# A change to a kernel

A Trainium2 kernel in Tile for eight cores. Each change is traced through the code before it is run; then its result is given, and at the end why.

## The reference

~~~python
import numpy as np
import jax
import jax.numpy as jnp
def _softmax(x, axis=-1):
    return jax.nn.softmax(x, axis=axis)
def _gelu(x):
    return jax.nn.gelu(x, approximate=True)
def _silu(x):
    return jax.nn.silu(x)
def _sigmoid(x):
    return jax.nn.sigmoid(x)
def _layernorm(x, axis=-1, eps=1e-05):
    m = jnp.mean(x, axis=axis, keepdims=True)
    v = jnp.var(x, axis=axis, keepdims=True)
    return (x - m) / jnp.sqrt(v + eps)
def _scatter_add(tgt, idx, src, axis=0):
    return tgt.at[idx].add(src)
def _segment_sum(src, seg, n):
    return jax.ops.segment_sum(src, seg, n)
kernel_name = 'mk_seq_postln_d1_jaxref_r8_39df27'
def setup_float32(seed: int=0):
    np.random.seed(seed)
    _w = jnp.asarray
    def _L0_attn_setup():
        import jax, jax.numpy as jnp
        import numpy as np
        D_MODEL = 128
        NUM_HEADS = 16
        D_K = D_MODEL // NUM_HEADS
        ROPE_THETA = 10000.0
        def _apply_rope(t):
            S, dk = (t.shape[-2], t.shape[-1])
            inv_freq = 1.0 / ROPE_THETA ** (jnp.arange(0, dk, 2) / dk)
            angles = jnp.outer(jnp.arange(S), inv_freq)
            cos = jnp.repeat(jnp.cos(angles), 2, axis=-1).astype(t.dtype)
            sin = jnp.repeat(jnp.sin(angles), 2, axis=-1).astype(t.dtype)
            t_even = t[..., 0::2]
            t_odd = t[..., 1::2]
            t_rot = jnp.stack([-t_odd, t_even], axis=-1).reshape(t.shape)
            return t * cos + t_rot * sin
        key = jax.random.key(0)
        kx, kq, kk, kv, ko = jax.random.split(key, 5)
        B, S = (4, 256)
        std = (2.0 / (D_MODEL + D_MODEL)) ** 0.5
        def w(k):
            return jax.random.truncated_normal(k, -3.0, 3.0, (D_MODEL, D_MODEL), jnp.float32) * std
        return {'x': jax.random.normal(kx, (B, S, D_MODEL), jnp.float32), 'Wq': w(kq), 'Wk': w(kk), 'Wv': w(kv), 'Wo': w(ko)}
    _L0_attn_in = _L0_attn_setup()
    def _L0_ffn_setup():
        import jax, jax.numpy as jnp
        import numpy as np
        B, S, H, E, F = (2, 256, 128, 8, 512)
        key = jax.random.key(0)
        k1, k2, k3, k4 = jax.random.split(key, 4)
        h = jax.random.normal(k1, (B, S, H), dtype=jnp.float32)
        Wr = jax.random.normal(k2, (H, E), dtype=jnp.float32) / np.sqrt(H)
        W1 = jax.random.normal(k3, (E, H, F), dtype=jnp.float32) / np.sqrt(H)
        W2 = jax.random.normal(k4, (E, F, H), dtype=jnp.float32) / np.sqrt(F)
        return {'h': h, 'Wr': Wr, 'W1': W1, 'W2': W2}
    _L0_ffn_in = _L0_ffn_setup()
    _d = {'L0_attn_x': _L0_attn_in['x'], 'L0_attn_Wq': _L0_attn_in['Wq'], 'L0_attn_Wk': _L0_attn_in['Wk'], 'L0_attn_Wv': _L0_attn_in['Wv'], 'L0_attn_Wo': _L0_attn_in['Wo'], 'L0_ffn_Wr': _L0_ffn_in['Wr'], 'L0_ffn_W1': _L0_ffn_in['W1'], 'L0_ffn_W2': _L0_ffn_in['W2']}
    _x0 = _d['L0_attn_x']
    _d['L0_attn_x'] = jax.random.normal(jax.random.fold_in(jax.random.key(0), 1), (4, 1024, 128), dtype=_x0.dtype)
    del _x0
    return _d
def reference_float32(L0_attn_x, L0_attn_Wq, L0_attn_Wk, L0_attn_Wv, L0_attn_Wo, L0_ffn_Wr, L0_ffn_W1, L0_ffn_W2):
    def _L0_attn_ref(x, Wq, Wk, Wv, Wo):
        import jax, jax.numpy as jnp
        import numpy as np
        D_MODEL = 128
        NUM_HEADS = 16
        D_K = D_MODEL // NUM_HEADS
        ROPE_THETA = 10000.0
        def _apply_rope(t):
            S, dk = (t.shape[-2], t.shape[-1])
            inv_freq = 1.0 / ROPE_THETA ** (jnp.arange(0, dk, 2) / dk)
            angles = jnp.outer(jnp.arange(S), inv_freq)
            cos = jnp.repeat(jnp.cos(angles), 2, axis=-1).astype(t.dtype)
            sin = jnp.repeat(jnp.sin(angles), 2, axis=-1).astype(t.dtype)
            t_even = t[..., 0::2]
            t_odd = t[..., 1::2]
            t_rot = jnp.stack([-t_odd, t_even], axis=-1).reshape(t.shape)
            return t * cos + t_rot * sin
        B, S, D = x.shape
        H, dk = (NUM_HEADS, D_K)
        q = jnp.einsum('bsi,io->bso', x, Wq).reshape(B, S, H, dk).swapaxes(1, 2)
        k = jnp.einsum('bsi,io->bso', x, Wk).reshape(B, S, H, dk).swapaxes(1, 2)
        v = jnp.einsum('bsi,io->bso', x, Wv).reshape(B, S, H, dk).swapaxes(1, 2)
        q = _apply_rope(q)
        k = _apply_rope(k)
        scores = jnp.einsum('bhqd,bhkd->bhqk', q, k) / dk ** 0.5
        causal = jnp.tril(jnp.ones((S, S), dtype=bool))
        scores = jnp.where(causal, scores, -jnp.inf)
        attn = jax.nn.softmax(scores, axis=-1)
        out = jnp.einsum('bhqk,bhkd->bhqd', attn, v)
        out = out.swapaxes(1, 2).reshape(B, S, D)
        return jnp.einsum('bsi,io->bso', out, Wo)
    def _L0_ffn_ref(h, Wr, W1, W2):
        import jax, jax.numpy as jnp
        import numpy as np
        B, S, H, E, F = (2, 256, 128, 8, 512)
        g = jax.nn.softmax(h @ Wr, axis=-1)
        top2_w, top2_idx = jax.lax.top_k(g, 2)
        top2_w = top2_w / jnp.sum(top2_w, axis=-1, keepdims=True)
        hid = jax.nn.relu(jnp.einsum('bsh,ehf->bsef', h, W1))
        expert_out = jnp.einsum('bsef,efh->bseh', hid, W2)
        top2_out = jnp.take_along_axis(expert_out, top2_idx[..., None], axis=2)
        return jnp.sum(top2_out * top2_w[..., None], axis=2)
    x = L0_attn_x
    x = _layernorm(x + _L0_attn_ref(x, L0_attn_Wq, L0_attn_Wk, L0_attn_Wv, L0_attn_Wo), axis=-1)
    x = _layernorm(x + _L0_ffn_ref(x, L0_ffn_Wr, L0_ffn_W1, L0_ffn_W2), axis=-1)
    return x
_drawn_inputs = setup_float32
def setup_float32(seed=0):
    import zlib
    import numpy as np
    out = dict(_drawn_inputs(seed))
    spreads = {}
    factors = {}
    for name, (base, spread) in spreads.items():
        noise = np.random.default_rng([zlib.crc32(name.encode()), seed]).standard_normal(out[name].shape)
        drawn = base * np.exp(spread * noise) if base else spread * noise
        out[name] = jnp.asarray(drawn.astype(out[name].dtype))
    for name, factor in factors.items():
        out[name] = (out[name] * factor).astype(out[name].dtype)
    return out
def setup_inputs():
    return {k: jnp.asarray(v).astype(jnp.bfloat16) for k, v in setup_float32(0).items()}
def reference(**inputs):
    out = reference_float32(**{k: v.astype(jnp.float32) for k, v in inputs.items()})
    return jax.tree.map(lambda v: v.astype(jnp.bfloat16), out)
~~~

## The kernel

This version passes the check below. Parts that the changes do not touch are left out, as marked.

~~~python
import numpy as np
import ml_dtypes
from concourse import bass, mybir
F32 = mybir.dt.float32
BF = mybir.dt.bfloat16
I32 = mybir.dt.int32
A = mybir.AluOpType
ACT = mybir.ActivationFunctionType
X = mybir.AxisListType.X
ET = mybir.EngineType
S, D, H, DK, E, F = 1024, 128, 16, 8, 8, 512
EPS = 1e-5
SC = float(1.0 / np.sqrt(DK))
BOUND = 60.0
BOUND_BITS = int(np.float32(BOUND / SC).view(np.int32))
NEG = -1e30
def input_shard_spec():
    return {"L0_attn_x": (("core_a", "core_b"), None, None)}
def _tables():
    b = ml_dtypes.bfloat16
    inv = 1.0 / 10000.0 ** (np.arange(0, DK, 2) / DK)
    ang = np.outer(np.arange(S), inv)
    cosT = np.tile(np.repeat(np.cos(ang), 2, axis=-1).T, (H, 1))
    sinT = np.tile(np.repeat(np.sin(ang), 2, axis=-1).T, (H, 1))
    both = np.stack([cosT, sinT], 1)
    ropek = both.reshape(128, 2, 4, 256).transpose(0, 2, 1, 3)
    ropeq = np.stack([both.reshape(128, 2, 4, 128, 2)[..., c].transpose(0, 2, 1, 3) for c in range(2)], 0)
    k = np.arange(128)[:, None]
    i = np.arange(64)[None, :]
    q = np.arange(128)[:, None]
    kk = np.arange(256)[None, :]
    cm = []
    for c in range(2):
        vis = 2 * i + c >= k
        cm.append(np.concatenate(
            [np.where(vis, 1.0, 0.0), np.where(vis, 0.0, NEG), np.where(2 * q + c >= kk, 0.0, NEG),
             np.eye(128) - 1.0 / 128], 1))
    hm = np.zeros((128, H))
    hm4 = np.zeros((128, 4))
    for h in range(H):
        hm[8 * h : 8 * h + 8, h] = 1.0
        hm4[8 * h : 8 * h + 8, h % 4] = 1.0
    small = np.concatenate([np.eye(128), hm, hm4, np.zeros((128, 108))], 1)
    return ropek.astype(b), ropeq.astype(b), np.stack(cm, 0).astype(b), small.astype(b)
class _Op:
    __slots__ = ("name", "opts", "deps", "after", "alloc", "frees", "cp", "succ", "tag")
    def __init__(self, name, opts, deps, alloc, frees, after):
        self.name, self.opts, self.deps, self.alloc, self.frees = name, opts, deps, alloc, frees
        self.after = after
        self.cp, self.succ = 0.0, []
class _Graph:
    P = {"boost": 0.0, "boost2": 60000.0, "actpen": 0.0, "win": 80.0, "phase": 1000.0, "YG": (1, 2, 1, 1), "defer": (2, 0, 5, 11)}
    LAT = {"PE": 190.0, "ACT": 210.0, "DVE": 130.0, "POOL": 130.0, "DMA": 0.0}
    def __init__(self, slots):
        self.ops, self.slots, self.gate = [], slots, {}
    def add(self, name, opts, deps=(), alloc=(), frees=(), after=None):
        op = _Op(name, opts, [d for d in deps if d is not None], list(alloc), list(frees), after)
        self.ops.append(op)
        return op
    def lat(self, d, eng):
        e = d.opts[0][0]
        return 10.0 if e == eng == "PE" else self.LAT[e]
    def plain(self):
        for op in self.ops:
            if op.opts[0][2]:
                op.opts[0][2]()
    def slot(self, entry, avail, fin):
        tags = [entry] if isinstance(entry, str) else [
            t for i, t in enumerate(entry) if i == 0 or self.gate[t] in fin
        ]
        tags = [t for t in tags if avail[t]]
        return min(tags, key=lambda t: min(avail[t])) if tags else None
    def run(self, free):
# ... lines 74 to 84 left out
        P = self.P
        for op in self.ops:
            if any(not isinstance(f[0], str) or f[0] in ("h", "y", "o") for f in op.frees):
                op.cp += P["boost"]
            if op.name[:2] in ("sq", "eg", "nm", "gm", "m8"):
                op.cp += P["boost2"]
        cols = {}
        free = dict(free)
        todo = list(self.ops)
        order = []
        while todo:
# ... lines 96 to 141 left out
            todo.remove(op)
            order.append((s, op, fn))
        for s, op, fn in order:
            if fn:
                fn()
        return order, max(fin.values())
def kernel(tc, ins, outs):
    nc = tc.nc
    x = ins["L0_attn_x"][0]
    ropek, ropeq, cmask, small = _tables()
    d_ropek = nc.inline_tensor(ropek, name="ropek_tab")
    d_ropeq = nc.inline_tensor(ropeq, name="ropeq_tab")
    d_cm = nc.inline_tensor(cmask, name="cm_tab")
# ... lines 155 to 161 left out
    ):
        x_sb = cp.tile([128, 4, 2, 128], BF, name="x_sb")
        xq_sb = cp.tile([128, 4, 128], BF, name="xq_sb")
        xv = x.rearrange("(t j p) d -> p t j d", t=4, j=2)
        xqv = x.rearrange("(t p c) d -> c p t d", t=4, c=2)
        smt = cp.tile([128, 256], BF, name="smt")
        cm = cp.tile([128, 512], BF, name="cm")
        wq = cp.tile([128, 128], BF, name="wq")
        wk = cp.tile([128, 128], BF, name="wk")
        wv = cp.tile([128, 128], BF, name="wv")
        wo = cp.tile([128, 128], BF, name="wo")
        wr = cp.tile([128, E], BF, name="wr")
        wrf = cp.tile([128, E], F32, name="wrf")
        tab = cp.tile([128, 4, 2, 384], BF, name="tab")
        w1 = cp.tile([128, E, 512], BF, name="w1")
        w2 = cp.tile([128, E, 4, 128], BF, name="w2")
        idb = smt[:, 0:128]
        hms = smt[:, 128:144]
        hm4 = smt[:, 144:148]
        mask01 = cm[:, 0:64]
        negm = cm[:, 64:128]
        ngq = cm[:, 128:384]
        cen = cm[:, 384:512]
        nhalf = cp.tile([128, 1], F32, name="nhalf")
        scr = cp.tile([128, 1], F32, name="scr")
        k4 = [cp.tile([128, 4, 256], BF, name=f"k4_{t}") for t in range(4)]
        q4 = [cp.tile([128, 4, 128], BF, name=f"q4_{t}") for t in range(4)]
        vaug = cp.tile([128, 8, H, 9], BF, name="vaug")
        pz = [cp.tile([128, 8, 128], BF, name=f"pz{i}") for i in range(4)]
        wqr = cp.tile([128, 128], BF, name="wqr")
        wkr = cp.tile([128, 128], BF, name="wkr")
        hmt = cp.tile([128, 4, 128], BF, name="hmt")
        wom = cp.tile([128, 1], F32, name="wom")
        woc = cp.tile([128, 128], F32, name="woc")
        woh = cp.tile([128, 128], BF, name="woh")
        wol = cp.tile([128, 128], BF, name="wol")
        xT = [cp.tile([128, 384], BF, name=f"xT{t}") for t in range(4)]
        kq = [cp.tile([128, 384], BF, name=f"kq{t}") for t in range(4)]
        am = cp.tile([128, 4, 3], F32, name="am")
        flag = cp.tile([1, 1], F32, name="flag")
        ot = [cp.tile([128, 128], BF, name=f"ot{t}") for t in range(4)]
        every = [cp.tile([128, 8, 128], BF, name=f"every{t}") for t in range(4)]
        with tc.manual_schedule(engines={ET.PE, ET.Activation, ET.DVE, ET.Pool, ET.SP}):
# ... lines 205 to 213 left out
            def xq_load(sl):
                nc.sync.dma_start(
                    out=xq_sb[:, sl], in_=xqv[bass.ds(csp, 1), :, sl, :].rearrange("o p t d -> p (o t) d")
                )
            def tabq_load(sl):
                nc.sync.dma_start(
                    out=tab[:, sl, :, 256:384],
                    in_=d_ropeq[bass.ds(csp, 1), :, sl, :, :].rearrange("o p t s n -> p (o t) s n"),
                )
# ... lines 223 to 236 left out
            P = _Graph.P
            f2s = [None] * 4
            def post(g, t, po_t, dep):
                st = {}
                def s1a():
                    st["rc"] = wp.tile([128, H, 1], F32, name="rc")
                    nc.vector.reciprocal(st["rc"][:], po_t()[:, :, 8:9])
                def s1b():
                    st["on"] = wp.tile([128, H, 8], BF, name="on")
                    nc.vector.tensor_tensor(
                        st["on"][:], po_t()[:, :, 0:8], st["rc"][:].broadcast_to([128, H, 8]), A.mult
                    )
                def s2a():
                    st["pt"] = psH.tile([128, 128], BF, name="pt", tag="h")
                    nc.tensor.transpose(st["pt"][:], st["on"][:].rearrange("p h d -> p (h d)"), idb)
                def cpy(dst, src, sl, eng, dt=BF):
                    def go():
                        st[dst] = wp.tile([128, 128], dt, name=dst)
                        if eng == "ACT":
                            nc.scalar.activation(st[dst][:], st[src][:, sl], ACT.Copy)
                        else:
                            nc.vector.tensor_copy(st[dst][:], st[src][:, sl])
                    return go
                lo, hi = slice(0, 128), slice(128, 256)
                xqT = xT[t][:, 256:384]
                def s3():
                    yy = st["yy"] = psH.tile([128, 256], F32, name="yy", tag="h")
                    nc.tensor.matmul(yy[:, lo], woh[:], st["onT"][:], start=True, stop=False)
                    nc.tensor.matmul(yy[:, lo], wol[:], st["onT"][:], start=False, stop=False)
                    nc.tensor.matmul(yy[:, lo], cen, xqT, start=False, stop=True)
                    nc.tensor.matmul(yy[:, hi], st["onT"][:], woh[:], start=True, stop=False)
                    nc.tensor.matmul(yy[:, hi], st["onT"][:], wol[:], start=False, stop=False)
                    nc.tensor.matmul(yy[:, hi], xqT, cen, start=False, stop=True)
                def small(nm, fn, w=1):
                    def go():
                        st[nm] = wp.tile([128, w], F32, name=nm)
                        fn(st[nm][:])
                    return go
# ... lines 275 to 284 left out
                def yev(eng):
                    def go():
                        st["yf"] = wp.tile([128, 256], F32, name="yf")
                        if eng == "ACT":
                            nc.scalar.activation(st["yf"][:], st["yy"][:], ACT.Copy)
                        else:
                            nc.vector.tensor_copy(st["yf"][:], st["yy"][:])
                    return go
                def sq():
                    jk = wp.tile([128, 128], BF, name="jk")
                    st["ss"] = wp.tile([128, 1], F32, name="ss")
                    nc.vector.scalar_tensor_tensor(
                        jk[:], st["yf"][:, hi], 1.0, st["yf"][:, hi], A.mult, A.mult, accum_out=st["ss"][:]
                    )
                hf = yc = g.add(f"yf{t}", [("ACT", 264, yev("ACT")), ("DVE", 331, yev("DVE"))], [yy, hb], frees=fr)
                def s6():
                    st["pl"] = psH.tile([128, E], F32, name="pl", tag="h")
                    nc.tensor.matmul(st["pl"][:], st["yf"][:, lo], wrf[:], start=True, stop=True)
                def s6d():
                    st["gm"] = wp.tile([128, E], F32, name="gm")
                    st["den"] = wp.tile([128, 1], F32, name="den")
                    nc.vector.scalar_tensor_tensor(
                        st["gm"][:], st["pl"][:], st["m8"][:, 1:2], st["eg"][:], A.is_ge, A.mult,
                        accum_out=st["den"][:],
                    )
                def setacc(o):
                    nc.vector.tensor_scalar(o, st["gm"][:], st["rd"][:], None, A.mult)
                    st["acc"] = st["yf"][:, hi]
                d = g.add(f"sq{t}", [("DVE", 202, sq)], [yc])
                vs = g.add(f"vs{t}", [("DVE", 69, small("vs", lambda o: nc.vector.tensor_scalar(
                    o, st["ss"][:], 1.0 / 128, EPS, A.mult, A.add)))], [d])
                v2 = g.add(f"v2{t}", [("DVE", 69, small("v2", lambda o: nc.vector.tensor_scalar(
                    o, st["vs"][:], EPS, None, A.mult)))], [vs])
                rs = g.add(f"rs{t}", [("POOL", 505, small("rs", lambda o: nc.gpsimd.tensor_tensor(
                    o, st["vs"][:], nhalf[:], A.pow)))], [vs])
                pl = g.add(f"pl{t}", [("PE", 230, s6)], [hf, wrfd], alloc=["h"])
                m8 = g.add(f"m8{t}", [("DVE", 73, small("m8", lambda o: nc.vector.max(o, st["pl"][:]), 8))], [pl])
                d = g.add(f"nm{t}", [("DVE", 130, small("nm", lambda o: nc.vector.tensor_scalar(
                    o, st["m8"][:, 0:1], st["rs"][:], -1.0, A.mult, A.mult)))], [m8, rs])
# ... lines 324 to 327 left out
                G = g.add(f"G{t}", [("DVE", 130, small("G", setacc, 8))], [d, yc])
                hid = {}
                oph, opy, YG = {}, {}, P["YG"][t]
                def f1(e):
                    def go():
                        if oph[e].tag == "h":
                            hid[e] = psH.tile([128, 4, 128], F32, name="phd", tag="h")
                        else:
                            hid[e] = psS.tile([128, 8, 128], F32, name="phd2", tag="s")[:, 0:4, :]
                        w1v = w1[:, e, :].rearrange("h (p a) -> h a p", a=4)
                        for f in range(4):
                            nc.tensor.matmul(hid[e][:, f, :], w1v[:, f, :], st["h1T"][:], start=True, stop=True)
                    return go
                def rl(e, eng):
                    def go():
                        hd = wp.tile([128, 4, 128], BF, name="hd", bufs=6)
                        if eng == "ACT":
                            nc.scalar.activation(hd[:], hid[e][:, :, :], ACT.Relu)
                        else:
                            nc.vector.tensor_scalar(hd[:], hid[e][:, :, :], 0.0, None, A.max)
                        hid[e] = hd
                    return go
                def f2(e):
                    def go():
                        if e % YG == 0:
                            if opy[e // YG].tag == "h":
                                st[f"pe{e // YG}"] = psH.tile([128, 4, 128], F32, name="pe", tag="h")
                            else:
                                st[f"pe{e // YG}"] = psS.tile([128, 8, 128], F32, name="pe2", tag="s")
                        for f in range(4):
                            nc.tensor.matmul(
                                st[f"pe{e // YG}"][:, e % YG, :], hid[e][:, f, :], w2[:, e, f, :],
                                start=f == 0, stop=f == 3,
                            )
                    return go
                def f3(e):
                    def go():
                        na = wp.tile([128, 128], F32, name="na", bufs=4)
                        nc.vector.scalar_tensor_tensor(
                            na[:], st[f"pe{e // YG}"][:, e % YG, :], st["G"][:, e : e + 1], st["acc"], A.mult, A.add
                        )
                        st["acc"] = na[:]
                    return go
# ... lines 371 to 385 left out
                def bn():
                    st["bs"] = wp.tile([128, 6], F32, name="bs")
                    nc.vector.bn_stats(st["bs"][:], st["acc"])
                d = g.add(f"bn{t}", [("DVE", 200, bn)], [acc])
                d = g.add(f"ag{t}", [("DVE", 75, small("mv", lambda o: nc.vector.bn_aggr(o, st["bs"][:]), 2))], [d])
                d = g.add(f"ve{t}", [("DVE", 69, small("ve", lambda o: nc.vector.tensor_tensor(
                    o, st["mv"][:, 1:2], st["v2"][:], A.add)))], [d, v2])
                d = g.add(f"rt{t}", [("POOL", 505, small("rt", lambda o: nc.gpsimd.tensor_tensor(
                    o, st["ve"][:], nhalf[:], A.pow)))], [d])
                g.add(f"ot{t}", [("DVE", 256, lambda: nc.vector.tensor_scalar(
                    ot[t][:], st["acc"], st["mv"][:, 0:1], st["rt"][:], A.subtract, A.mult))], [d])
# ... lines 397 to 399 left out
            def dma(name, t):
                return g.add(name, [("DMA", t, None)])
# ... lines 402 to 404 left out
            dtq = [dma(f"tabq{t}", (4900, 9000, 9000, 9000)[t]) for t in range(4)]
            dsm, dwk, dwq, dwv = dma("sm", 2750), dma("wk", 3200), dma("wq", 4100), dma("wv", 4600)
            dcm, dwo, dwr = dma("cm", 9500), dma("wo", 9800), dma("wr", 10000)
            dw1, dw2 = dma("w1", 13200), dma("w2", 16500)
            k4z = [
                g.add(f"k4z{t}", [("POOL", 881, lambda t=t: nc.gpsimd.memset(k4[t][:], 0.0)),
                                  ("DVE", 332, lambda t=t: nc.vector.memset(k4[t][:], 0.0))])
                for t in range(4)
            ]
            pzz = g.add("pzz", [("POOL", 1762, lambda: [nc.gpsimd.memset(pz[i][:, :, 0:64], 0.0) for i in range(4)])])
            vone = g.add("vone", [("POOL", 565, lambda: nc.gpsimd.memset(vaug[:, :, :, 8:9], 1.0))])
            def wrot(w, wr_, d):
                def go():
                    a = w[:].rearrange("p (i two) -> p i two", two=2)
                    b = wr_[:].rearrange("p (i two) -> p i two", two=2)
                    nc.vector.tensor_scalar(b[:, :, 0:1], a[:, :, 1:2], -1.0, None, A.mult)
                    nc.vector.tensor_copy(b[:, :, 1:2], a[:, :, 0:1])
                return g.add("wrot", [("DVE", 204, go)], [d])
            ckr, cqr = wrot(wk, wkr, dwk), wrot(wq, wqr, dwq)
            hmtd = g.add("hmt", [("ACT", 478, lambda: nc.scalar.activation(
                hmt[:], hm4.unsqueeze(2).broadcast_to([128, 4, 128]), ACT.Copy))], [dsm])
            wrfd = g.add("wrf", [("DVE", 73, lambda: nc.vector.tensor_copy(wrf[:], wr[:]))], [dwr])
            def wcen():
                nc.vector.tensor_reduce(wom[:], wo[:], X, A.add)
            def wcen2():
                nc.vector.tensor_scalar(wom[:], wom[:], 1.0 / 128, None, A.mult)
# ... lines 431 to 436 left out
            def setup(t):
                def tr(lo, hi):
                    def go():
                        p = st0["pst", t, lo] = psH.tile([128, 3, 128], BF, name="pst", tag="h")
                        for c in range(lo, hi):
                            nc.tensor.transpose(p[:, c, :], x_sb[:, t, c, :] if c < 2 else xq_sb[:, t, :], idb)
                    return go
                def ev(lo, hi, eng):
                    def go():
                        o, i = xT[t][:, 128 * lo : 128 * hi], st0["pst", t, lo][:, lo:hi, :].rearrange("d c n -> d (c n)")
                        if eng == "ACT":
                            nc.scalar.activation(o, i, ACT.Copy)
                        else:
                            nc.vector.tensor_copy(o, i)
                    return go
                def pr(nm, wa, wb, lo, hi):
                    def go():
                        if t == 0 and lo == 0:
                            p = st0[nm, t, lo] = psS.tile([128, 1024], F32, name=nm, tag="s")
                        else:
                            p = st0[nm, t, lo] = psH.tile([128, 384], F32, name=nm, tag="h")
                        if lo < 2:
                            nc.tensor.matmul(p[:, 0:256], wa[:], xT[t][:, 0:256], start=True, stop=True)
                        if hi > 2:
                            nc.tensor.matmul(p[:, 256:384], wb[:], xT[t][:, 256:384], start=True, stop=True)
                    return go
                def mu(nm, tn, j, lo, hi):
                    sl = slice(128 * lo, 128 * hi)
                    def go():
                        st0[tn, t, lo] = wp.tile([128, 384], BF, name=tn, bufs=5)
                        nc.vector.tensor_tensor(
                            st0[tn, t, lo][:, sl], st0[nm, t, lo][:, sl], tab[:, t, j, sl], A.mult
                        )
                    return go
                def ad(eng, lo, hi):
                    sl = slice(128 * lo, 128 * hi)
                    def go():
                        eng.tensor_tensor(kq[t][:, sl], st0["t1", t, lo][:, sl], st0["t2", t, lo][:, sl], A.add)
                    return go
                def kc(i, eng):
                    def go():
                        r = slice(32 * i, 32 * i + 32)
                        if eng is nc.scalar:
                            eng.activation(k4[t][r, i, :], kq[t][r, 0:256], ACT.Copy)
                        else:
                            eng.tensor_copy(k4[t][r, i, :], kq[t][r, 0:256])
                    return go
                def qm(eng):
                    def go():
                        eng.tensor_tensor(
                            q4[t][:], hmt[:], kq[t][:, 256:384].unsqueeze(1).broadcast_to([128, 4, 128]), A.mult
                        )
                    return go
                def vp():
                    p = st0["psv", t] = psH.tile([128, 2, H, 8], F32, name="psv", tag="h")
                    for j in range(2):
                        nc.tensor.matmul(
                            p[:, j, :, :].rearrange("p h d -> p (h d)"),
                            xT[t][:, 128 * j : 128 * j + 128], wv[:], start=True, stop=True,
                        )
                def ve(eng):
                    def go():
                        o = vaug[:, 2 * t : 2 * t + 2, :, 0:8]
                        if eng == "ACT":
                            nc.scalar.activation(o, st0["psv", t][:], ACT.Copy)
                        else:
                            nc.vector.tensor_copy(o, st0["psv", t][:])
                    return go
                def ab():
                    nc.vector.tensor_reduce(
                        am[:, t, :], kq[t][:].rearrange("p (a n) -> p a n", a=3), X, A.max, apply_absolute_value=True
                    )
                parts = []
                for lo, hi in ([(0, 2), (2, 3)] if t == 0 else [(0, 3)]):
# ... lines 511 to 525 left out
                    parts.append((x_, g.add(f"ad{n}", [("DVE", 65 + 67 * w, ad(nc.vector, lo, hi)),
                                                       ("POOL", 288 * w, ad(nc.gpsimd, lo, hi))], [a, b])))
                xt, d = parts[0]
                dq = parts[-1][1]
                q = g.add(f"qm{t}", [("DVE", 335, qm(nc.vector)), ("POOL", 1107, qm(nc.gpsimd))], [dq, hmtd])
                d = [
                    g.add(f"kc{t}{i}", [("DVE", 135, kc(i, nc.vector)), ("POOL", 336, kc(i, nc.gpsimd)),
                                        ("ACT", 307, kc(i, nc.scalar))], [d, k4z[t]])
                    for i in range(4)
                ]
# ... lines 536 to 540 left out
            for t in range(4):
                q, ks, v, m = setup(t)
                sq.append(q), sk.append(ks), sv.append(v), sa.append(m)
            ps, pt = {}, {}
            def scores(i):
                t, kb, half = chunks[i]
                n = 512 if kb <= 2 * t else 256
                ko = 128 * (kb % 2)
                def go():
                    ps[i] = psS.tile([128, 2, 512], F32, name="ps", tag="s")
                    for j in range(2):
                        nc.tensor.matmul(
                            ps[i][:, j, 0:n], k4[kb // 2][:, 2 * half + j, ko : ko + 128],
                            q4[t][:] if n == 512 else q4[t][:, :, 64:128], start=True, stop=True,
                        )
                return go
            def expo(i):
                t, kb, half = chunks[i]
                def go():
                    if kb <= 2 * t:
                        p = ppool.tile([128, 8, 128], BF, name="p")
                        nc.scalar.activation(
                            p[:].rearrange("p h n -> p (h n)"), ps[i][:].rearrange("p g n -> p (g n)"), ACT.Exp, scale=SC
                        )
                    else:
                        p = pz[2 * (t % 2) + half]
                        nc.scalar.activation(
                            p[:, :, 64:128].rearrange("p (g h) n -> p g h n", g=2),
                            ps[i][:, :, 0:256].rearrange("p g (h n) -> p g h n", h=4), ACT.Exp, scale=SC,
                        )
                    pt[i] = p
                return go
            def mask(i, eng):
                t, kb, half = chunks[i]
                def go():
                    v = pt[i][:, :, 0:64] if kb == 2 * t else pt[i][:, :, 64:128]
                    eng.tensor_tensor(v, v, mask01.unsqueeze(1).broadcast_to([128, 8, 64]), A.mult)
                return go
            def pv(i):
                t, kb, half = chunks[i]
                def go():
                    if kb == 0 and half == 0:
                        po[t] = psH.tile([128, H, 9], F32, name="po", tag="h")
                    for j in range(8):
                        h = 8 * half + j
                        nc.tensor.matmul(
                            po[t][:, h, :], pt[i][:, j, :], vaug[:, kb, h, :],
                            start=(kb == 0 and h == 0), stop=(kb == 2 * t + 1), skip_group_check=True,
                        )
                return go
            prev, eo = None, []
            for i, (t, kb, half) in enumerate(chunks):
                full = kb <= 2 * t
                s = g.add(f"sc{i}", [("PE", 526 if full else 266, scores(i))],
                          [sq[t], *sk[kb // 2][2 * half : 2 * half + 2]], alloc=["s"])
                prev = e = g.add(f"ex{i}", [("ACT", 904 if full else 478, expo(i))], [s] + ([] if full else [pzz]),
                                 after=prev, alloc=["p" if full else "pz"], frees=[("s", i, 1)])
                eo.append(e)
            g.gate["s"] = s
            firstpv, done = None, []
            for i, (t, kb, half) in enumerate(chunks):
                pd = [eo[i]]
                full = kb <= 2 * t
                if kb >= 2 * t:
                    pd = [g.add(f"mk{i}", [("POOL", 1107, mask(i, nc.gpsimd)), ("DVE", 335, mask(i, nc.vector))],
                                [eo[i], dcm])]
                first = kb == 0 and half == 0
                p = g.add(f"pv{i}", [("PE", 200, pv(i))],
                          pd + [sv[kb // 2]] + ([eo[max(i, last[t] - P["defer"][t])]] if first else [firstpv]),
                          alloc=["h"] if first else [], frees=[("p" if full else "pz", i, 1)])
                if first:
                    firstpv = p
                done.append(p)
                if i == last[t]:
                    post(g, t, lambda t=t: po[t], [done[j] for j, c in enumerate(chunks) if c[0] == t])
            order, est = g.run({"PE": 300.0, "ACT": 3500.0, "DVE": 300.0, "POOL": 1000.0})
            print("schedule estimate", est)
        ov = outs[0].rearrange("b (t p c) d -> t p b (c d)", t=4, c=2)
# ... lines 619 to 630 left out
~~~

## The check

Each version is built for the chip and then run in the instruction-level simulator with its race detector on. The run must end, and the outputs must be finite and agree with the reference within bounds. A version can fail by a data race, a semaphore race, a deadlock, NaN or inf, wrong values, a read of memory that it has not written, or a refusal by the build. The simulator fills memory that was never written with NaN and refuses most reads of bytes that still belong to an earlier tile. Tile gives a tile its slot at its first write; tiles of one tag take their slots in the order in which the code first writes them, while other ready work may be reordered; a deadlock over slots is found when the kernel is built.

## Change 1, to the kernel above

~~~diff
--- before.py
+++ after.py
@@ -4,6 +4,7 @@
 F32 = mybir.dt.float32
 BF = mybir.dt.bfloat16
 I32 = mybir.dt.int32
+I16 = mybir.dt.int16
 A = mybir.AluOpType
 ACT = mybir.ActivationFunctionType
 X = mybir.AxisListType.X
@@ -16,6 +17,8 @@
 NEG = -1e30
 def input_shard_spec():
     return {"L0_attn_x": (("core_a", "core_b"), None, None)}
+def _spare(h):
+    return (64 if h < 8 else -64) + 32 * (h // 4) + h % 4
 def _tables():
     b = ml_dtypes.bfloat16
     inv = 1.0 / 10000.0 ** (np.arange(0, DK, 2) / DK)
@@ -33,15 +36,17 @@
     for c in range(2):
         vis = 2 * i + c >= k
         cm.append(np.concatenate(
-            [np.where(vis, 1.0, 0.0), np.where(vis, 0.0, NEG), np.where(2 * q + c >= kk, 0.0, NEG),
-             np.eye(128) - 1.0 / 128], 1))
+            [np.where(vis, 0xFFFF, 0).astype(np.uint16).view(b), np.where(vis, 0.0, NEG).astype(b), np.where(2 * q + c >= kk, 0.0, NEG).astype(b),
+             (np.eye(128) - 1.0 / 128).astype(b)], 1))
     hm = np.zeros((128, H))
-    hm4 = np.zeros((128, 4))
+    hm8 = np.zeros((128, 8))
+    sel = np.zeros((128, 8))
     for h in range(H):
         hm[8 * h : 8 * h + 8, h] = 1.0
-        hm4[8 * h : 8 * h + 8, h % 4] = 1.0
-    small = np.concatenate([np.eye(128), hm, hm4, np.zeros((128, 108))], 1)
-    return ropek.astype(b), ropeq.astype(b), np.stack(cm, 0).astype(b), small.astype(b)
+        hm8[8 * h : 8 * h + 8, 4 * (h // 8) + h % 4] = 1.0
+        sel[_spare(h), 4 * (h // 8) + h % 4] = 1.0
+    small = np.concatenate([np.eye(128), hm, hm8, sel, np.zeros((128, 96))], 1)
+    return ropek.astype(b), ropeq.astype(b), np.stack(cm, 0).view(np.int16), small.astype(b)
 class _Op:
     __slots__ = ("name", "opts", "deps", "after", "alloc", "frees", "cp", "succ", "tag")
     def __init__(self, name, opts, deps, alloc, frees, after):
@@ -49,7 +54,7 @@
         self.after = after
         self.cp, self.succ = 0.0, []
 class _Graph:
-    P = {"boost": 0.0, "boost2": 60000.0, "actpen": 0.0, "win": 80.0, "phase": 1000.0, "YG": (1, 2, 1, 1), "defer": (2, 0, 5, 11)}
+    P = {"boost": 1500, "boost2": 20000, "actpen": 0, "win": 5, "phase": 1000.0, "gcost": 100.0, "boost3": 10000, "YG": (4, 2, 2, 1), "defer": (2, 3, 1, 5)}
     LAT = {"PE": 190.0, "ACT": 210.0, "DVE": 130.0, "POOL": 130.0, "DMA": 0.0}
     def __init__(self, slots):
         self.ops, self.slots, self.gate = [], slots, {}
@@ -86,6 +91,8 @@
         for op in self.ops:
             if any(not isinstance(f[0], str) or f[0] in ("h", "y", "o") for f in op.frees):
                 op.cp += P["boost"]
+            if op.name[:2] in ("ab", "fl", "gu"):
+                op.cp += P["boost3"]
             if op.name[:2] in ("sq", "eg", "nm", "gm", "m8"):
                 op.cp += P["boost2"]
         cols = {}
@@ -141,9 +148,11 @@
             fin[op], chosen[op] = f, eng
             todo.remove(op)
             order.append((s, op, fn))
+        self.now = []
         for s, op, fn in order:
             if fn:
                 fn()
+            self.now.append(op.name)
         return order, max(fin.values())
 def kernel(tc, ins, outs):
     nc = tc.nc
@@ -165,7 +174,7 @@
         xv = x.rearrange("(t j p) d -> p t j d", t=4, j=2)
         xqv = x.rearrange("(t p c) d -> c p t d", t=4, c=2)
         smt = cp.tile([128, 256], BF, name="smt")
-        cm = cp.tile([128, 512], BF, name="cm")
+        cm = cp.tile([128, 512], I16, name="cm")
         wq = cp.tile([128, 128], BF, name="wq")
         wk = cp.tile([128, 128], BF, name="wk")
         wv = cp.tile([128, 128], BF, name="wv")
@@ -177,27 +186,30 @@
         w2 = cp.tile([128, E, 4, 128], BF, name="w2")
         idb = smt[:, 0:128]
         hms = smt[:, 128:144]
-        hm4 = smt[:, 144:148]
-        mask01 = cm[:, 0:64]
-        negm = cm[:, 64:128]
-        ngq = cm[:, 128:384]
-        cen = cm[:, 384:512]
+        hm8 = smt[:, 144:152]
+        sel = smt[:, 152:160]
+        keep = cm[:, 0:64]
+        negm = cm[:, 64:128].bitcast(BF)
+        ngq = cm[:, 128:384].bitcast(BF)
+        cen = cm[:, 384:512].bitcast(BF)
         nhalf = cp.tile([128, 1], F32, name="nhalf")
         scr = cp.tile([128, 1], F32, name="scr")
-        k4 = [cp.tile([128, 4, 256], BF, name=f"k4_{t}") for t in range(4)]
-        q4 = [cp.tile([128, 4, 128], BF, name=f"q4_{t}") for t in range(4)]
+        k4 = cp.tile([128, 4, 4, 256], BF, name="k4")
+        q4 = [cp.tile([128, 8, 128], BF, name=f"q4_{t}") for t in range(4)]
         vaug = cp.tile([128, 8, H, 9], BF, name="vaug")
         pz = [cp.tile([128, 8, 128], BF, name=f"pz{i}") for i in range(4)]
         wqr = cp.tile([128, 128], BF, name="wqr")
         wkr = cp.tile([128, 128], BF, name="wkr")
-        hmt = cp.tile([128, 4, 128], BF, name="hmt")
+        hmt = cp.tile([128, 8, 128], BF, name="hmt")
         wom = cp.tile([128, 1], F32, name="wom")
         woc = cp.tile([128, 128], F32, name="woc")
         woh = cp.tile([128, 128], BF, name="woh")
         wol = cp.tile([128, 128], BF, name="wol")
         xT = [cp.tile([128, 384], BF, name=f"xT{t}") for t in range(4)]
         kq = [cp.tile([128, 384], BF, name=f"kq{t}") for t in range(4)]
-        am = cp.tile([128, 4, 3], F32, name="am")
+        am = cp.tile([128, 3, 4], F32, name="am")
+        amr = cp.tile([128, 2], F32, name="amr")
+        bq = cp.tile([128, 1], BF, name="bq")
         flag = cp.tile([1, 1], F32, name="flag")
         ot = [cp.tile([128, 128], BF, name=f"ot{t}") for t in range(4)]
         every = [cp.tile([128, 8, 128], BF, name=f"every{t}") for t in range(4)]
@@ -407,8 +419,8 @@
             dcm, dwo, dwr = dma("cm", 9500), dma("wo", 9800), dma("wr", 10000)
             dw1, dw2 = dma("w1", 13200), dma("w2", 16500)
             k4z = [
-                g.add(f"k4z{t}", [("POOL", 881, lambda t=t: nc.gpsimd.memset(k4[t][:], 0.0)),
-                                  ("DVE", 332, lambda t=t: nc.vector.memset(k4[t][:], 0.0))])
+                g.add(f"k4z{t}", [("POOL", 881, lambda t=t: nc.gpsimd.memset(k4[:, t].bitcast(I32), 0)),
+                                  ("DVE", 332, lambda t=t: nc.vector.memset(k4[:, t].bitcast(I32), 0))])
                 for t in range(4)
             ]
             pzz = g.add("pzz", [("POOL", 1762, lambda: [nc.gpsimd.memset(pz[i][:, :, 0:64], 0.0) for i in range(4)])])
@@ -421,8 +433,12 @@
                     nc.vector.tensor_copy(b[:, :, 1:2], a[:, :, 0:1])
                 return g.add("wrot", [("DVE", 204, go)], [d])
             ckr, cqr = wrot(wk, wkr, dwk), wrot(wq, wqr, dwq)
-            hmtd = g.add("hmt", [("ACT", 478, lambda: nc.scalar.activation(
-                hmt[:], hm4.unsqueeze(2).broadcast_to([128, 4, 128]), ACT.Copy))], [dsm])
+            hmtd = [
+                g.add(f"hmt{i}", [("ACT", 478, lambda i=i: nc.scalar.activation(
+                    hmt[:, 4 * i : 4 * i + 4, :], hm8[:, 4 * i : 4 * i + 4].unsqueeze(2).broadcast_to([128, 4, 128]),
+                    ACT.Copy))], [dsm])
+                for i in range(2)
+            ]
             wrfd = g.add("wrf", [("DVE", 73, lambda: nc.vector.tensor_copy(wrf[:], wr[:]))], [dwr])
             def wcen():
                 nc.vector.tensor_reduce(wom[:], wo[:], X, A.add)
@@ -477,14 +493,16 @@
                     def go():
                         r = slice(32 * i, 32 * i + 32)
                         if eng is nc.scalar:
-                            eng.activation(k4[t][r, i, :], kq[t][r, 0:256], ACT.Copy)
+                            eng.activation(k4[r, t, i, :], kq[t][r, 0:256], ACT.Copy)
                         else:
-                            eng.tensor_copy(k4[t][r, i, :], kq[t][r, 0:256])
-                    return go
-                def qm(eng):
+                            eng.tensor_copy(k4[r, t, i, :], kq[t][r, 0:256])
+                    return go
+                def qm(half, eng):
+                    hs = slice(4 * half, 4 * half + 4)
                     def go():
                         eng.tensor_tensor(
-                            q4[t][:], hmt[:], kq[t][:, 256:384].unsqueeze(1).broadcast_to([128, 4, 128]), A.mult
+                            q4[t][:, hs, :], hmt[:, hs, :],
+                            kq[t][:, 256:384].unsqueeze(1).broadcast_to([128, 4, 128]), A.mult,
                         )
                     return go
                 def vp():
@@ -504,7 +522,7 @@
                     return go
                 def ab():
                     nc.vector.tensor_reduce(
-                        am[:, t, :], kq[t][:].rearrange("p (a n) -> p a n", a=3), X, A.max, apply_absolute_value=True
+                        am[:, :, t], kq[t][:].rearrange("p (a n) -> p a n", a=3), X, A.max, apply_absolute_value=True
                     )
                 parts = []
                 for lo, hi in ([(0, 2), (2, 3)] if t == 0 else [(0, 3)]):
@@ -527,7 +545,10 @@
                                                        ("POOL", 288 * w, ad(nc.gpsimd, lo, hi))], [a, b])))
                 xt, d = parts[0]
                 dq = parts[-1][1]
-                q = g.add(f"qm{t}", [("DVE", 335, qm(nc.vector)), ("POOL", 1107, qm(nc.gpsimd))], [dq, hmtd])
+                q = [
+                    g.add(f"qm{t}{i}", [("DVE", 335, qm(i, nc.vector)), ("POOL", 1107, qm(i, nc.gpsimd))], [dq, hmtd[i]])
+                    for i in range(2)
+                ]
                 d = [
                     g.add(f"kc{t}{i}", [("DVE", 135, kc(i, nc.vector)), ("POOL", 336, kc(i, nc.gpsimd)),
                                         ("ACT", 307, kc(i, nc.scalar))], [d, k4z[t]])
@@ -542,16 +563,17 @@
                 q, ks, v, m = setup(t)
                 sq.append(q), sk.append(ks), sv.append(v), sa.append(m)
             ps, pt = {}, {}
-            def scores(i):
+            def scores(i, redo=False):
                 t, kb, half = chunks[i]
                 n = 512 if kb <= 2 * t else 256
                 ko = 128 * (kb % 2)
                 def go():
-                    ps[i] = psS.tile([128, 2, 512], F32, name="ps", tag="s")
+                    if not redo:
+                        ps[i] = psS.tile([128, 2, 512], F32, name="ps", tag="s")
                     for j in range(2):
                         nc.tensor.matmul(
-                            ps[i][:, j, 0:n], k4[kb // 2][:, 2 * half + j, ko : ko + 128],
-                            q4[t][:] if n == 512 else q4[t][:, :, 64:128], start=True, stop=True,
+                            ps[i][:, j, 0:n], k4[:, kb // 2, 2 * half + j, ko : ko + 128],
+                            q4[t][:, 4 * half : 4 * half + 4, 128 - n // 4 : 128], start=True, stop=True,
                         )
                 return go
             def expo(i):
@@ -574,45 +596,128 @@
                 t, kb, half = chunks[i]
                 def go():
                     v = pt[i][:, :, 0:64] if kb == 2 * t else pt[i][:, :, 64:128]
-                    eng.tensor_tensor(v, v, mask01.unsqueeze(1).broadcast_to([128, 8, 64]), A.mult)
+                    v = v.bitcast(I16)
+                    eng.tensor_tensor(v, v, keep.unsqueeze(1).broadcast_to([128, 8, 64]), A.bitwise_and)
                 return go
-            def pv(i):
+            def pv(i, src=None):
                 t, kb, half = chunks[i]
                 def go():
-                    if kb == 0 and half == 0:
+                    if kb == 0 and half == 0 and src is None:
                         po[t] = psH.tile([128, H, 9], F32, name="po", tag="h")
                     for j in range(8):
                         h = 8 * half + j
                         nc.tensor.matmul(
-                            po[t][:, h, :], pt[i][:, j, :], vaug[:, kb, h, :],
+                            po[t][:, h, :], (src or pt[i])[:, j, :], vaug[:, kb, h, :],
                             start=(kb == 0 and h == 0), stop=(kb == 2 * t + 1), skip_group_check=True,
                         )
                 return go
+            def flag1():
+                nc.vector.tensor_reduce(amr[:, 0:1], am[:, 0:2, :].rearrange("p a t -> p (a t)"), X, A.max)
+            def flag2():
+                nc.vector.tensor_reduce(amr[:, 1:2], am[:, 2, :], X, A.max)
+            def flag3():
+                nc.vector.tensor_tensor(bq[:], amr[:, 0:1], amr[:, 1:2], A.mult)
+            def flag4():
+                st0["pf"] = psH.tile([128, H], F32, name="pf", tag="h")
+                nc.tensor.matmul(st0["pf"][:], bq[:].broadcast_to([128, 128]), hms, start=True, stop=True)
+            def flag5():
+                nc.vector.tensor_reduce(flag[:], st0["pf"][0:1, :], X, A.max)
+            def rowmax(t):
+                mc = wp.tile([128, H, 2], F32, name="mc")
+                nc.vector.memset(mc[:], NEG)
+                for h in range(H):
+                    for u in range(t // 2 + 1):
+                        w = min(2, t + 1 - 2 * u)
+                        pm = psH.tile([128, 2, 256], F32, name="pm", tag="h")
+                        nc.tensor.matmul(
+                            pm[:, 0:w, :], q4[t][:, 4 * (h // 8) + h % 4, :], k4[:, 2 * u : 2 * u + w, h // 4, :],
+                            start=True, stop=True,
+                        )
+                        if u == t // 2:
+                            nc.vector.tensor_tensor(pm[:, w - 1, :], pm[:, w - 1, :], ngq, A.add)
+                        nc.vector.tensor_reduce(mc[:, h, u : u + 1], pm[:, 0:w, :].rearrange("p w n -> p (w n)"), X, A.max)
+                mcb = wp.tile([128, 4, 32], BF, name="mcb")
+                nc.vector.memset(mcb[:], 0.0)
+                mx = wp.tile([128, H], F32, name="mx")
+                nc.vector.tensor_reduce(mx[:], mc[:], X, A.max)
+                for b0, h0 in ((2, 0), (0, 8)):
+                    nc.vector.tensor_scalar(
+                        mcb[:, b0 : b0 + 2, 0:4], mx[:, h0 : h0 + 8].rearrange("p (g h) -> p g h", h=4), -1.0, None, A.mult
+                    )
+                pmt = psH.tile([128, 128], BF, name="pmt", tag="h")
+                nc.tensor.transpose(pmt[:], mcb[:].rearrange("p b n -> p (b n)"), idb)
+                add = wp.tile([128, 8, 128], BF, name="add")
+                nc.vector.tensor_tensor(
+                    add[:], sel.unsqueeze(2).broadcast_to([128, 8, 128]),
+                    pmt[:].unsqueeze(1).broadcast_to([128, 8, 128]), A.mult,
+                )
+                nc.vector.tensor_tensor(q4[t][:], q4[t][:], add[:], A.add)
+            def guard():
+                done_ops = list(g.now)
+                assert not any(nm[:2] == "pv" for nm in done_ops)
+                r = nc.values_load(
+                    flag[0:1, 0:1].bitcast(I32), engines=[ET.PE, ET.DVE, ET.Activation],
+                    skip_runtime_bounds_check_because="any bit pattern is a valid outcome",
+                )
+                with tc.If(r > BOUND_BITS, preferred_fallthrough_block=False):
+                    for i in range(4):
+                        b0 = 64 * (1 - i // 2) + 32 * (i % 2)
+                        nc.vector.memset(k4[b0 : b0 + 32, :, i, :], 1.0)
+                    for t in range(4):
+                        rowmax(t)
+                    for nm in done_ops:
+                        if nm[:2] != "sc":
+                            continue
+                        i = int(nm[2:])
+                        if f"ex{i}" not in done_ops:
+                            scores(i, True)()
+                            continue
+                        t, kb, half = chunks[i]
+                        c0 = 0 if kb <= 2 * t else 64
+                        w = 128 - c0
+                        for j in range(2):
+                            sc = psH.tile([128, 512], F32, name="sc", tag="h")
+                            nc.tensor.matmul(
+                                sc[:, 0 : 4 * w], k4[:, kb // 2, 2 * half + j, 128 * (kb % 2) : 128 * (kb % 2) + 128],
+                                q4[t][:, 4 * half : 4 * half + 4, c0:128], start=True, stop=True,
+                            )
+                            nc.scalar.activation(
+                                pt[i][:, 4 * j : 4 * j + 4, c0:128],
+                                sc[:, 0 : 4 * w].rearrange("p (h n) -> p h n", h=4), ACT.Exp, scale=SC,
+                            )
+                        if f"mk{i}" in done_ops:
+                            mask(i, nc.vector)()
             prev, eo = None, []
             for i, (t, kb, half) in enumerate(chunks):
                 full = kb <= 2 * t
                 s = g.add(f"sc{i}", [("PE", 526 if full else 266, scores(i))],
-                          [sq[t], *sk[kb // 2][2 * half : 2 * half + 2]], alloc=["s"])
+                          [sq[t][half], *sk[kb // 2][2 * half : 2 * half + 2]], alloc=["s"])
                 prev = e = g.add(f"ex{i}", [("ACT", 904 if full else 478, expo(i))], [s] + ([] if full else [pzz]),
                                  after=prev, alloc=["p" if full else "pz"], frees=[("s", i, 1)])
                 eo.append(e)
             g.gate["s"] = s
+            d = g.add("fl1", [("DVE", 75, flag1)], sa)
+            d2 = g.add("fl2", [("DVE", 70, flag2)], sa)
+            d = g.add("fl3", [("DVE", 69, flag3)], [d, d2])
+            d = g.add("fl4", [("PE", 60, flag4)], [d], alloc=["h"])
+            d = g.add("fl5", [("DVE", 75, flag5)], [d], frees=[("h", "pf", 1)])
+            grd = g.add("guard", [("PE", P["gcost"], guard)], [d, dcm], alloc=["h"], frees=[("h", "grd", 1)])
             firstpv, done = None, []
             for i, (t, kb, half) in enumerate(chunks):
                 pd = [eo[i]]
                 full = kb <= 2 * t
                 if kb >= 2 * t:
-                    pd = [g.add(f"mk{i}", [("POOL", 1107, mask(i, nc.gpsimd)), ("DVE", 335, mask(i, nc.vector))],
+                    pd = [g.add(f"mk{i}", [("POOL", 806, mask(i, nc.gpsimd)), ("DVE", 335, mask(i, nc.vector))],
                                 [eo[i], dcm])]
                 first = kb == 0 and half == 0
                 p = g.add(f"pv{i}", [("PE", 200, pv(i))],
-                          pd + [sv[kb // 2]] + ([eo[max(i, last[t] - P["defer"][t])]] if first else [firstpv]),
+                          pd + [sv[kb // 2], grd] + ([eo[max(i, last[t] - P["defer"][t])]] if first else [firstpv]),
                           alloc=["h"] if first else [], frees=[("p" if full else "pz", i, 1)])
                 if first:
                     firstpv = p
                 done.append(p)
                 if i == last[t]:
-                    post(g, t, lambda t=t: po[t], [done[j] for j, c in enumerate(chunks) if c[0] == t])
+                    post(g, t, lambda t=t: po[t], [grd] + [done[j] for j, c in enumerate(chunks) if c[0] == t])
             order, est = g.run({"PE": 300.0, "ACT": 3500.0, "DVE": 300.0, "POOL": 1000.0})
             print("schedule estimate", est)
         ov = outs[0].rearrange("b (t p c) d -> t p b (c d)", t=4, c=2)
~~~

### Trace

1. The hunks, in diff order.
   - Header: `I16` added; `_spare(h)` added.
   - `_tables`: the 0/1 mask becomes 0xFFFF/0 bits and the mask table is viewed as int16. `hm4` becomes `hm8`, `sel` is added, and the padding goes from 108 to 96 columns.
   - `_Graph.P`: new priorities, `YG` (4,2,2,1), `defer` (2,3,1,5), new keys `gcost` and `boost3`. `run` now records emitted names in `self.now`.
   - Tiles: `cm` is I16; `keep`, `negm`, `ngq`, `cen` are views of it; `k4` is one tile [128,4,4,256]; `q4[t]` and `hmt` have 8 slots; `am` is [128,3,4]; `amr` and `bq` are new.
   - Setup ops: `k4z` clears as I32, `hmt` and `qm` split into two ops, `kc` and `ab` get new indices.
   - Chunk ops: `scores` picks a half of `q4`; `mask` becomes a bitwise AND; `pv` gains `src`.
   - New: `flag1` to `flag5`, `rowmax`, `guard` with `tc.If`, their graph ops, and `grd` as a dependency of every `pv` and of `post`.

2. Table widths. `small`: 128 + 16 + 8 + 8 + 96 = 256, which matches `smt` [128, 256]. `hm8 = smt[:, 144:152]` and `sel = smt[:, 152:160]` follow the concatenation. `cm`: 64 + 64 + 256 + 128 = 512. Every part is bf16 before the concatenation, so `.view(np.int16)` keeps bits and shape. Bits 0xFFFF would be a NaN as bf16, but `keep` is read only as int16. The other three views are bitcast back to BF at 64, 128 and 384, equal element size, so offsets hold.

3. Does the new `q4` layout still give each head its own score? `hm8` sets rows 8h..8h+7 in column 4*(h//8) + h%4. Slot 0 holds heads 0 and 4, slot 3 heads 3 and 7, slot 4 heads 8 and 12. `scores` uses `k4[:, kb // 2, 2 * half + j, ...]`, nonzero only in rows 32i..32i+31 with i = 2*half + j, which are heads 4i..4i+3.
   - Half 0, j 0, slot 0: head 4 sits in rows 32..39, where `k4` slot 0 is zero, so head 0 remains.
   - Half 1, j 1, i 3, slot 7: heads 11 and 15; rows 96..127 keep head 15.
   Output position j, h is head 8*half + 4j + h, which `pv` reads as `h = 8 * half + j` over its eight columns. The scores are unchanged.

4. Slice in `scores`: `128 - n // 4 : 128` is 0:128 for n 512 and 64:128 for n 256, so 512 or 256 moving columns. Each j goes to its own 2 KiB bank of `ps`. Dependencies: `sq[t][half]` orders the half of `q4` actually read, and `sk[...]` the two `k4` slots. `qm` for half i waits for `hmtd[i]`, which writes that half of `hmt`. The return of `setup` is in left-out lines, so its pairing is taken only from `sq.append(q)`.

5. Is `k4` fully written before its matmul? `k4[:, t].bitcast(I32)` is [128,4,128], covering all 2 KiB of block t. `kc` then writes `k4[r, t, i, :]`, and each depends on `k4z[t]`. Zero rows exist before any read. `k4` keeps 8 KiB in total; `q4` grows 4 KiB and `hmt` 1 KiB. The printed constants are far below the partition, so space is not close.

6. Mask: `v.bitcast(I16)` is a 2-byte view of `p`, ANDed with `keep` and written back in place. 0xFFFF keeps the bits, 0 gives +0.0; the same pass as multiplying by 1 or 0. On VectorE the AND passes raw bits, exact for 16 bits, as the Trainium skill's page on DVE operands says. The Pool option touches SBUF only. Is a 16-bit AND accepted on Pool? The Trainium skill does not say; nothing printed closes this, and it stays as a build risk.

7. Flag path. `ab` writes `am[:, :, t]` for t 0..3, all 12 values, and `fl1` and `fl2` depend on `sa`. `amr[:, 0:1]` takes the k maxima, `amr[:, 1:2]` the q maxima; `bq` is their product. `fl4` multiplies a column broadcast of `bq` with `hms`, both bf16, into `pf` [128,16]; partition 0 holds the per-head sums of 8 products. `flag5` reduces one row to `flag` [1,1]. All links are dependencies in order fl1, fl2, fl3, fl4, fl5, guard.

8. Is the branch taken on the test data? `BOUND_BITS` stands for 60 * sqrt(8), about 169.7. With weights of standard deviation about 0.088 over 128 inputs, q and k have deviation near 1, maxima about 3.3 per row; 8 * 11 is near 90, and a larger head still stays under 170. A positive float compares as its int bits. The branch body is built but not expected to run.

9. The body must still be legal and right. Spare rows: heads 0..3 get 64..67, heads 4..7 get 96..99, heads 8..11 get 0..3, heads 12..15 get 32..35. `b0` for i 0..3 is 64, 96, 0, 32, the same rows, all in the other half's partitions, where `q4` slots of that half are zero. `mcb[:, b0:b0+2, 0:4]` with (2, 0) and (0, 8) lands at columns 64, 96 and 0, 32, which agrees. After transposition row `_spare(h)` holds -max of head h, and `sel` admits it only in that head's slot. Exp then sees s - max.

10. `rowmax` trips: t 0 has u 0, w 1; t 3 has u 0, w 2 and u 1, w 2, with `ngq` on block w - 1 = 1, which is block 3. Output is 512 fp32 at most, one bank. Each vector op there has at most one PSUM input (`pm` with `ngq`, `pmt` with `sel`). `mc` is preset to NEG, so unused columns are written. The `pm` tiles follow one another within the block, each released by its reduce.

11. Engines in the block: PE, DVE and Activation, the same as `engines=[ET.PE, ET.DVE, ET.Activation]`; the mask is forced to `nc.vector`. Does anything read a released `p` there? Only `pv` frees `p`, and every `pv` depends on `grd`, so `pt[i]` of a finished `ex` still owns its slot. The assert about "pv" follows from that dependency, unless a left-out setup op carries the same prefix.

12. Can withholding all `pv` close a cycle? Exps may fill the `p` slots and stall, but `guard` needs only `sa`, the flags and `dcm`. None of the printed flag ops needs a `p` slot, and `po` takes its "h" slot only after the guard. The emission order comes from the scheduler, so each engine's wait points backwards. The core of `run` is left out. In the printed part `self.now` is filled after each `fn()`, before the guard reads it.

13. `YG` 4 for t 0: `e % 4` indexes 0..3 of `pe` [128,4,128], or the first four of `pe2`. Four groups share a bank, each opening with `start=f == 0`; a start clears bits, not data, over the bank, and the groups run one after another, so finished sums survive. `f3` reads column `e % YG` of the same tile, ordered by Tile within one tensor. `defer` (2,3,1,5) only selects an earlier `eo` index, bounded by `max(i, ...)`.

14. Weighing. Indices, dependencies and the values path close. The riskiest new access is the read and rewrite of `pt`, `ps`, `k4` and `q4` inside `tc.If`; `pd + [sv[kb // 2], grd]` closes the ordering of `pt` against `pv`. Remaining risks are the Pool AND at build, and slot pressure in the left-out scheduler under the new priorities. No definite fault is found, so the forecast is a pass.

Verdict before the run: it passes the check (chance of passing: 73 in 100).

### Result

The version passed the check.

## Why change 1 passed

A near version produced NaN or inf:

~~~text
concourse.bass_interp.WorkerFailure: Worker process crashed during simulation: 1 (exit code 1), 2 (exit code 1), 3 (exit code 1), 4 (exit code 1), 5 (exit code 1), 6 (exit code 1), 7 (exit code 1), 8 (exit code 1)
Worker 1 raised bass_rust.NonfiniteError: cm_tab has 4096 nan elements, 6.25%
(The other workers' errors are in this exception's `raised`, and on stderr.)
~~~

From that version to this one (the hunks that bear on the fault; 7 others are left out):

~~~diff
--- before.py
+++ after.py
@@ -5,4 +5,5 @@
 BF = mybir.dt.bfloat16
 I32 = mybir.dt.int32
+I16 = mybir.dt.int16
 A = mybir.AluOpType
 ACT = mybir.ActivationFunctionType
@@ -46,5 +47,5 @@
         sel[_spare(h), 4 * (h // 8) + h % 4] = 1.0
     small = np.concatenate([np.eye(128), hm, hm8, sel, np.zeros((128, 96))], 1)
-    return ropek.astype(b), ropeq.astype(b), np.stack(cm, 0), small.astype(b)
+    return ropek.astype(b), ropeq.astype(b), np.stack(cm, 0).view(np.int16), small.astype(b)
 class _Op:
     __slots__ = ("name", "opts", "deps", "after", "alloc", "frees", "cp", "succ", "tag")
@@ -174,5 +175,5 @@
         xqv = x.rearrange("(t p c) d -> c p t d", t=4, c=2)
         smt = cp.tile([128, 256], BF, name="smt")
-        cm = cp.tile([128, 512], BF, name="cm")
+        cm = cp.tile([128, 512], I16, name="cm")
         wq = cp.tile([128, 128], BF, name="wq")
         wk = cp.tile([128, 128], BF, name="wk")
@@ -188,11 +189,11 @@
         hm8 = smt[:, 144:152]
         sel = smt[:, 152:160]
-        keep = cm[:, 0:64].bitcast(mybir.dt.int16)
-        negm = cm[:, 64:128]
-        ngq = cm[:, 128:384]
-        cen = cm[:, 384:512]
+        keep = cm[:, 0:64]
+        negm = cm[:, 64:128].bitcast(BF)
+        ngq = cm[:, 128:384].bitcast(BF)
+        cen = cm[:, 384:512].bitcast(BF)
         nhalf = cp.tile([128, 1], F32, name="nhalf")
         scr = cp.tile([128, 1], F32, name="scr")
-        k4 = [cp.tile([128, 4, 256], BF, name=f"k4_{t}") for t in range(4)]
+        k4 = cp.tile([128, 4, 4, 256], BF, name="k4")
         q4 = [cp.tile([128, 8, 128], BF, name=f"q4_{t}") for t in range(4)]
         vaug = cp.tile([128, 8, H, 9], BF, name="vaug")
~~~

The place that broke in the near version was the mask table. `np.where(vis, 0xFFFF, 0)` stores the bit pattern 0xFFFF, a NaN when the element type is bf16. This version returns `np.stack(cm, 0).view(np.int16)` and loads it into `cp.tile([128, 512], I16, name="cm")`. `keep` is therefore an integer in the table, in the tile and in the view that the AND reads, and only `negm`, `ngq` and `cen`, which hold finite bf16, are bitcast to `BF`.

The near version returned `np.stack(cm, 0)` as bf16 into a `BF` tile and bitcast only `keep`. Its message names `cm_tab` itself: 4096 NaN, 6.25%. One core's slice is 128 × 512 = 65536 elements. With c = 0, `2 * i + c >= k` holds for 2i + 1 rows at each i, and the sum over 64 values of i is 4096, so the count matches one half of the table.

The rule that fits the message and the diff is that the simulator counts NaN in `cm_tab` by the element type in which it is stored and loaded, whatever a later view does with the bits. Table and tile changed type together, so the two runs do not tell which of the two types the check goes by. The AND needs only the bits; the Trainium skill says bit-vector mode passes them raw on VectorE. The near version died at this error, so its run does not judge its other differences.

On a chip. No chip run of this version is shown, and a pass in the simulator leaves that open.

The trace in hindsight. Step 2 looked at the right place: it noted that 0xFFFF "would be a NaN as bf16". Its closing reason, that `keep` is read only as int16, holds in the near version too, so it does not tell the two apart; what does is the int16 type of the table and the tile, and the step did not name the finiteness check. Step 12 is false in "`guard` needs only `sa`, the flags and `dcm`": `fl4` and `guard` each also carry `alloc=["h"]`. The pass closes the deadlock doubt for this schedule. It does not show that Pool accepts the 16-bit AND, since `mk` also offers DVE and the choice lies in the left-out part of `run`. Step 13 is false in "only selects an earlier `eo` index": for t 2 and 3 `defer` falls from 5 to 1 and from 11 to 5, so `last[t] - P["defer"][t]` is a later index than before, and the first `pv` waits for a later exp. Step 7's order is loose: `fl2` depends on `sa`, not on `fl1`, and both feed `fl3`. Step 8's estimate that the branch is not taken is a guess, and no output shows it. Steps 4, 12 and 14 rest partly on left-out lines of `setup` or `run`.

To carry over. When a float table is made to carry bit masks, check the element type of the table and of the tile it is loaded into, not only the view the consuming instruction reads: here the simulator refused 0xFFFF in a bf16 table.
